# A change to a kernel

A Trainium2 kernel in raw Bass for eight cores. Each change is traced through the code before it is run; then its result is given, and at the end why.

## The inputs

The reference program's inputs, by name, type and shape, before any split over the cores:

~~~text
x: float32 [2, 512, 128]
cond_1024: float32 [2, 128]
L0_cond_w_q: float32 [128, 128]
L0_cond_b_q: float32 [128]
L0_cond_w_k: float32 [128, 128]
L0_cond_b_k: float32 [128]
L0_cond_w_v: float32 [128, 128]
L0_cond_b_v: float32 [128]
L0_cond_w_o: float32 [128, 128]
L0_cond_b_o: float32 [128]
L0_cond_w_f1: float32 [128, 512]
L0_cond_b_f1: float32 [512]
L0_cond_w_f2: float32 [512, 128]
L0_cond_b_f2: float32 [128]
L0_cond_w_ada: float32 [128, 768]
L0_cond_b_ada: float32 [768]
L0_ffn_wqkv: float32 [2, 128, 1536]
L0_ffn_q_scale: float32 [2, 64]
L0_ffn_k_scale: float32 [2, 64]
L0_ffn_wo: float32 [2, 512, 128]
L0_ffn_ln_g: float32 [2, 128]
L0_ffn_ln_b: float32 [2, 128]
L0_ffn_w1: float32 [2, 128, 682]
L0_ffn_b1: float32 [2, 682]
L0_ffn_w2: float32 [2, 341, 128]
L0_ffn_b2: float32 [2, 128]
~~~

## The kernel

This version passes the check below. Parts that the changes do not touch are left out, as marked.

~~~python
import math
from contextlib import ExitStack
import concourse.bass as bass
from concourse import mybir
F32 = mybir.dt.float32
F16 = mybir.dt.float16
BF16 = mybir.dt.bfloat16
I32 = mybir.dt.int32
ALU = mybir.AluOpType
ACT = mybir.ActivationFunctionType
AXX = mybir.AxisListType.X
P = 128
CORES_PER_BATCH = 4
WARM = 14
WIN = 64
QK_SCALE = 8.0
HALO = 2 * (WIN + 2)
EPS = 1e-7
MAX_TANH = 0.99998998641967773438
MAX_ARTANH = 0.5 * math.log((1 + MAX_TANH) / (1 - MAX_TANH))
EXP_SCALE_BITS = 12
RSQRT_MAGIC = 0x5F1A3FF9
RSQRT_A1, RSQRT_B1 = -3.1810379028320312, 2.9611756801605225
RSQRT_A2, RSQRT_B2 = -0.677375078201294, 0.9602981805801392
SMALL_NORM = 1 / 32
SMALL_RATIO = math.atanh(SMALL_NORM) / SMALL_NORM
# ... lines 27 to 45 left out
def adaln_ffn_kernel(nc, x, ada_pack, eye_pack, pre_pack, post_pack, local_pack, layer_pack, out):
    S, D = x.shape
    T = S // P
    TQ = LOCAL_TILES
# ... lines 50 to 62 left out
    with ExitStack() as ctx:
        def sb(name, shape, dt=F32):
            return ctx.enter_context(nc.sbuf_tensor(name, shape, dt))
        bank = ctx.enter_context(nc.psum_tensor("bank", [P, 8, 512], F32))
        def bk(i, n=512, at=0):
            return bank[:, i, at:at + n]
# ... lines 69 to 91 left out
        shift = parts["shift"].rearrange("p (k m) -> p k m", k=3)
        wqkv = [parts["wqkv", l] for l in range(DEPTH)]
        wqk_half = [parts["wqk_half", l] for l in range(DEPTH)]
        wo = [parts["wo", l].rearrange("p (c n) -> p c n", n=D) for l in range(DEPTH)]
        w1 = [parts["w1", l] for l in range(DEPTH)]
        w2 = [parts["w2", l].rearrange("p (c n) -> p c n", n=D) for l in range(DEPTH)]
        b1 = [parts["b1", l].rearrange("p (k c) -> p k c", k=2) for l in range(DEPTH)]
        ln = [parts["ln", l] for l in range(DEPTH)]
        b2 = [parts["b2", l] for l in range(DEPTH)]
        eye_h = sb("eye_h", [P, P], F16)
        eye_b = sb("eye_b", [P, P], BF16)
        mask_b = sb("mask_b", [P, NW, P], BF16)
        ones_col = sb("ones_col", [P, 1])
        warm = sb("warm", [P, P], F16)
        room = sb("room", [P, 9 * 1024])
        def carve(at, pattern, dt=F32, **sizes):
            n = math.prod(sizes.values()) // (4 // mybir.dt.size(dt))
            a = room[:, at[0]:at[0] + n]
            at[0] += n
            return (a if dt == F32 else a.bitcast(dt)).rearrange(f"p ({pattern}) -> p {pattern}", **sizes)
        in_attention, in_layers = [0], [0]
        x_in = sb("x_in", [P, T, D])
        cond_rep = sb("cond_rep", [P, P])
        ada_col = sb("ada_col", [P, 2])
        ada_row = sb("ada_row", [P, 4, D])
        bn6 = sb("bn6", [P, T, 12])
        mean_var = sb("mean_var", [P, T, 2])
        sml = sb("sml", [P, 32, T])
# ... lines 120 to 122 left out
        xn = sb("xn", [P, T, D])
# ... lines 124 to 161 left out
        v_loc = sb("v_loc", [P, NW, LH, LD + 1])
        q_loc = sb("q_loc", [P, PAIRS, QN])
        k_loc = sb("k_loc", [P, PAIRS, SQ])
        less_max = sb("less_max", [P, NW, PAIRS])
        less_logit = sb("less_logit", [P, NW, PAIRS])
        p_loc = sb("p_loc", [P, NW, PAIRS, P])
        pT_loc = sb("pT_loc", [P, NW, PAIRS, P])
        o_den = sb("o_den", [P, NW, PAIRS])
        o_loc = sb("o_loc", [P, NW, PAIRS, LD])
# ... lines 171 to 177 stand in the diff
        ls_mm lmax_s lp_s lpT_mm lpT_act lpT_dve lpv_mm lo_s loT_mm loT_s lwo_mm lx1_s lsh_mm lhn_s lhT_mm lhT_act lhT_dve lg_mm la_mm lgate_s lff_s lf2_mm""".split()
        q = {n: ctx.enter_context(nc.semaphore(n)) for n in names}
        ADA, ROW, XT, NORMS = 7, 0, (6, 1), 7
        QKV = (2, 3, 4, 5)
        IDLE = 5
        KT, QT = (0, 2, 4, 5), (6, 7)
        TURN, HEADS_T = 6, 5
        WO, H2T, Z, ZN, Z2 = 7, 4, (0, 1, 2, 3), (6, 7), (4, 5)
        of_tile = [range(4 * t, 4 * t + 4) for t in range(TQ)]
        each = lambda i: [of_tile[t][i] for t in range(TQ)]
# ... lines 188 to 192 left out
        F_GATE, F_HID, F_UP, F_OUT, F_HT = each(0), each(1), each(2), each(2), each(3)
# ... lines 194 to 196 left out
        def twice(a):
            return a.rearrange("p t h d -> p (t h) d").unsqueeze(2).to_broadcast([P, a.shape[1] * H, 2, HD])
# ... lines 199 to 213 left out
                sp.dma_start(out[t * P:(t + 1) * P, :], x_layer[:, DEPTH, t, :]).then_inc(q["out_s"], 16)
            sp.wait_ge(q["out_s"], 16 * TQ)
        @block.gpsimd
        def _(pool):
            pool_v = nc.gpsimd
            pool_v.memset(q_pad[:, :, :, :].rearrange("p g j t -> p (g j t)").bitcast(I32), 0).then_inc(q["zero_s"], 1)
            pool_v.memset(v_aug[:, :, :, :], 0.0).then_inc(q["zero_s"], 1)
            pool.wait_ge(q["zero_s"], 2)
# ... lines 222 to 232 stand in the diff
                to = u_kv[:, t, :, :, :].rearrange("p i h d -> p (i h d)")
                pool_v.tensor_tensor(to, to, b_kvq[:, 0:2 * D], ALU.add).then_inc(q["u_pool"], 1)
            pool.wait_ge(q["zero_s"], 3)
            pool.wait_ge(q["head_s"], 1)
            kv_f = factor[:, 0:2 * T * H].rearrange("p (t i h) -> p t i h", t=T, i=2)
            for t in range(T):
                pool_v.tensor_tensor(v_aug[:, t, :, 0:HD], u_kv[:, t, 1, :, :],
                                     kv_f[:, t, 1, :].unsqueeze(2).to_broadcast([P, H, HD]), ALU.mult).then_inc(q["v_s"], 1)
            pool.wait_ge(q["high_s"], 3)
            ks = four(k_split[:, T // 2:])
            pool_v.tensor_tensor(ks[:, :, 1:4:2, :], twice(k_f[:, T // 2:]), ks[:, :, 0:3:2, :], ALU.subtract).then_inc(q["late_split_s"], 1)
            pool.wait_ge(q["local_in"], 16)
            for l in range(DEPTH):
                for x in range(2):
# ... lines 247 to 252 stand in the diff
                    pool_v.tensor_tensor(k_rot[:, r, :], k_terms[:, r, 0, :], k_terms[:, r, 1, :], ALU.add).then_inc(q["lkrot_s"], 1)
                for r in range(PAIRS):
                    pool.wait_ge(q["lqterms_s"], l * PAIRS + r + 1)
                    pool_v.tensor_tensor(q_loc[:, r, :], q_terms[:, r, 0, :], q_terms[:, r, 1, :], ALU.add).then_inc(q["lqrot_s"], 1)
                for t in range(TQ):
                    half = slice(WIN, P) if t == 0 else slice(0, WIN)
# ... lines 259 to 264 stand in the diff
            def stay_awake(spare, n):
                for _ in range(n):
                    mm(bk(spare), warm[:, :], warm[:, :].unsqueeze(1).to_broadcast([P, 4, P]), start=True, stop=True)
            pe.wait_ge(q["warm_s"], 1)
            stay_awake(QKV[0], WARM)
            pe.wait_ge(q["ada_in"], 16)
            for k in range(2):
                last = mm(bank[:, ADA, k:k + 1], w_ada[:, k * D:(k + 1) * D], parts["cond"], start=True, stop=True)
            last.then_inc(q["ada_mm"], 1)
            pe.wait_ge(q["cond_rep_s"], 1)
            mm(bk(ROW), cond_rep[:, :], w_ada[:, 2 * D:6 * D], start=True, stop=True).then_inc(q["ada_mm"], 1)
            stay_awake(QKV[0], 6)
            pe.wait_ge(q["eye_in"], 16)
            for t in range(T):
                pe.wait_ge(q["xn_s"], t + 1)
                tr(bank[:, XT[t // 2], t % 2 * P:(t % 2 + 1) * P], xn[:, t, :], eye_f).then_inc(q["xT_mm"], 1)
            pe.wait_ge(q["pre_in"], 16)
            def project_in(t):
                pe.wait_ge(q["hT_s"], t // 2 + 1)
                n = 3 * D if t < TQ else 2 * D
                mm(bk(QKV[t], n), hT[:, t * P:(t + 1) * P], w_kvq[:, 0:n], start=True, stop=True).then_inc(q["qkv_mm"], 1)
            project_in(0)
            for i, half in enumerate((1, 0)):
                pe.wait_ge(q["hsq_s"], i + 1)
                for t in range(half * T // 2, (half + 1) * T // 2):
                    last = mm(bank[:, NORMS, 16 + t:17 + t], hT_sq[:, t * P:(t + 1) * P], ones_col[:, :], start=True, stop=True)
            last.then_inc(q["hn_mm"], 1)
            for t in range(1, T):
                project_in(t)
            for step, n in ((1, 6), (TQ, 21)):
                pe.wait_ge(q["u_s"], step)
                stay_awake(XT[0], n)
            pe.wait_ge(q["head_s"], 1)
            stay_awake(XT[0], 10)
            pe.wait_ge(q["eyes"], 1)
            for split, to, n, done in ((q_split, QT, TQ, "qT_mm"), (k_split, KT, T, "kT_mm")):
                for t in range(n):
                    if t < T // 2:
                        pe.wait_ge(q["split_s"], 1 if split is q_split else 2)
                    else:
                        pe.wait_ge(q["late_split_s"], 1)
                    for g in range(G):
                        last = tr(bank[:, to[t], :].bitcast(F16)[:, g * P:(g + 1) * P],
                                  split[:, t, 4 * g:4 * g + 4, :, :].rearrange("p a b c -> p (a b c)"), eye_h[:, :])
                    last.then_inc(q[done], 1)
                stay_awake(XT[1], 2 if split is q_split else 4)
            def scores(n):
# ... lines 312 to 321 left out
                for hp in range(2):
                    two = slice(64 * hp, 64 * hp + 64)
                    last = mm(bk(2 * (n % 2) + hp, 2 * width), k_T[two, g, kt * P:(kt + 1) * P],
                              q_pad[two, g, 2 * hp:2 * hp + 2, first:first + width], start=True, stop=True)
                last.then_inc(q["scores_mm"], 1)
            def weigh(n):
# ... lines 328 to 330 left out
                if n == 0:
                    pe.wait_ge(q["v_s"], T)
                if kt == 0 and u >= 2:
                    pe.wait_ge(q["oraw_s"], u - 1)
                for j in range(4):
                    last = mm(bank[32 * j:32 * j + 32, 4 + u % 2, 0:width], v_aug[:, kt, 4 * g + j, :],
# ... lines 337 to 368 left out
            pe.wait_ge(q["tanh_in"], 1)
            stay_awake(IDLE, 24)
            pe.wait_ge(q["ln_num"], 2)
            stay_awake(IDLE, 24)
            for t in range(TQ):
                pe.wait_ge(q["h2_s"], t + 1)
                last = tr(bank[:, H2T, t * P:(t + 1) * P], xn[:, t, :], eye_f)
# ... lines 376 to 384 left out
            def z_norm(c):
                pe.wait_ge(q["zsq_s"], c + 1)
                for t in range(TQ):
                    last = mm(bk(ZN[t], 1), z_sq[:, c, t * P:(t + 1) * P], ones_col[:, :], start=(c == 0), stop=(c == FC - 1))
# ... lines 389 to 398 left out
            pe.wait_ge(q["tanh_in"], 2)
# ... lines 400 to 408 left out
            def keys(l, r):
# ... lines 410 to 413 left out
                for i, w in enumerate((wqkv, wqk_half)):
                    last = mm(bk(L_K[r], SQ, i * SQ), w[l][:, INNER + r * P:INNER + (r + 1) * P], hs_T[:, :], start=True, stop=True)
                last.then_inc(q["lk_mm"], 1)
            def queries(l, r):
                for i, w in enumerate((wqkv, wqk_half)):
# ... lines 419 to 423 left out
            def key_norms(l):
                pe.wait_ge(q["lkterms_s"], l * PAIRS + L_K.index(L_KN) + 1)
                for r in range(PAIRS):
                    pe.wait_ge(q["lksq_s"], l * PAIRS + r + 1)
                    for c in range(SQ // WIN):
                        last = mm(bank[32 * c:32 * c + 32, L_KN, 0:WIN], gather[:, r, :], k_sq[:, r, c * WIN:(c + 1) * WIN],
                                  start=(r == 0), stop=(r == PAIRS - 1), skip_group_check=True)
                last.then_inc(q["lkn_mm"], 1)
            def query_norms(l):
                for r in range(PAIRS):
                    pe.wait_ge(q["lqsq_s"], l * PAIRS + r + 1)
                    for c in range(P // 32):
                        at = min(c, NW - 1) * WIN
                        last = mm(bank[32 * c:32 * c + 32, L_KN, WIN:2 * WIN], gather[:, r, :], q_sq[:, r, at:at + WIN],
# ... lines 438 to 447 left out
            def query_scales(l):
                pe.wait_ge(q["lkterms_s"], l * PAIRS + L_K.index(L_QI) + 1)
                for a in range(2):
                    last = mm(bank[WIN * a:WIN * a + WIN, L_QI, 0:NW * PAIRS], qk_inv[:, WIN:2 * WIN], pick[:, a, :],
                              start=True, stop=True, skip_group_check=True)
                last.then_inc(q["lpick_mm"], 1)
            def window_mask(l, j):
# ... lines 455 to 458 left out
                mm(bk(W_S[j]), eye_b[:, :], mask_b[:, j, :].unsqueeze(1).to_broadcast([P, PAIRS, P]), start=True, stop=False)
            def window_scores(l, j):
                pe.wait_ge(q["lqrot_s"], (l + 1) * PAIRS)
                pe.wait_ge(q["lkeys_s"], l * SQ // WIN + j + 2)
                for r in range(PAIRS):
                    for a in range(2):
                        head = slice(WIN * a, WIN * a + WIN)
                        last = mm(bank[head, W_S[j], r * P:(r + 1) * P], q_loc[head, r, j * WIN:(j + 1) * WIN],
                                  k_loc[head, r, j * WIN:j * WIN + P], start=False, stop=(r == PAIRS - 1))
                last.then_inc(q["ls_mm"], 1)
            def window_transpose(l, j):
                for r in range(PAIRS):
                    pe.wait_ge(q["lp_s"], (l * NW + j) * PAIRS + r + 1)
                    last = tr(bank[:, W_PT[j], r * P:(r + 1) * P], p_loc[:, j, r, :], eye_f)
                last.then_inc(q["lpT_mm"], 1)
            def window_values(l, j):
# ... lines 475 to 482 left out
                for r in range(PAIRS):
                    for a in range(2):
                        last = mm(bank[WIN * a:WIN * a + WIN, W_PV[j], r * (LD + 1):(r + 1) * (LD + 1)],
# ... lines 486 to 488 left out
            def window_out(l, j):
                pe.wait_ge(q["lo_s"], l * NW + j + 1)
                for r in range(2):
                    last = tr(bank[:, W_OT[j], r * P:(r + 1) * P],
# ... lines 493 to 500 left out
            def shifted(l, t):
                pe.wait_ge(q["lx1_s"], l * TQ + t + 1)
                x_b = x_between[:, l]
                last = mm(bk(F_UP[t], 64), shift[:, t, :], x_b[:, t, 64:D], start=True, stop=(t == 0), skip_group_check=True)
                if t:
                    last = mm(bk(F_UP[t], 64), shift[:, 2, :], x_b[:, t - 1, 64:D], start=False, stop=True, skip_group_check=True)
                last.then_inc(q["lsh_mm"], 1)
            def norm_T(l, t):
                pe.wait_ge(q["lhn_s"], l * TQ + t + 1)
                tr(bk(F_HT[t], P), xn[:, t, :], eye_f).then_inc(q["lhT_mm"], 1)
            def up(l, t, to, at, done):
                pe.wait_ge(q[("lhT_act", "lhT_dve")[t]], l + 1)
                for c, (c0, cn) in enumerate(HC):
                    last = mm(bank[0:cn, to[t], c * P:(c + 1) * P], w1[l][:, at + c0:at + c0 + cn], hT[:, t * P:(t + 1) * P], start=True, stop=True)
                last.then_inc(q[done], 1)
            def down(l, t):
                for c, (c0, cn) in enumerate(HC):
# ... lines 518 to 564 left out
        def _(act):
            ac = nc.scalar.activation
            def logs(step, n):
                act.wait_ge(q["ln_num"], step)
                ac(sml[:, 2, 0:n], sml[:, 0, 0:n], ACT.Ln, bias=ones_col[:, 0:1], scale=1.0)
                ac(sml[:, 3, 0:n], sml[:, 0, 0:n], ACT.Ln, bias=ones_col[:, 0:1], scale=-1.0).then_inc(q["ln_den"], 1)
            def tanh(step):
                act.wait_ge(q["tanh_in"], step)
                ac(sml[:, 9, 0:TQ], sml[:, 8, 0:TQ], ACT.Tanh).then_inc(q["tanh_s"], 1)
            nc.scalar.preload_act_table(ACT.Ln)
            logs(1, T)
            act.wait_ge(q["ada_s"], 1)
            act.wait_ge(q["xT_mm"], T)
            for half in (1, 0):
                if half == 0:
                    act.wait_ge(q["hT_s"], 1)
                ac(hT_sq[:, half * S // 2:(half + 1) * S // 2], bk(XT[half], S // 2), ACT.Square,
                   scale=ada_col[:, 1:2], bias=ada_col[:, 0:1]).then_inc(q["hsq_s"], 1)
            act.wait_ge(q["cut_s"], 1)
            for t in range(TQ, T):
                act.wait_ge(q["qkv_mm"], t + 1)
                ac(u_kv[:, t, :, :, :].rearrange("p i h d -> p (i h d)"), bk(QKV[t], 2 * D), ACT.Copy, scale=sml[:, 7, t:t + 1]).then_inc(q["ucut_s"], 1)
            for t in range(T):
                if t < TQ:
                    act.wait_ge(q["u_s"], t + 1)
                else:
                    act.wait_ge(q["u_pool"], t - TQ + 1)
                if t < TQ:
                    ac(u_sq[:, t, 2 * D:], u_q[:, t, :, :].rearrange("p h d -> p (h d)"), ACT.Square)
                ac(u_sq[:, t, 0:2 * D], u_kv[:, t, :, :, :].rearrange("p i h d -> p (i h d)"), ACT.Square).then_inc(q["usq_s"], 1)
            nc.scalar.preload_act_table(ACT.Exp)
            act.wait_ge(q["kq_f_s"], 1)
            ac(four(q_split)[:, :, 0:2, :], twice(q_f), ACT.Copy).then_inc(q["high_s"], 1)
            for half in range(T // 2):
                ts_ = slice(2 * half, 2 * half + 2)
                act.wait_ge(q["kq_f_s"], 2 + half)
                ac(four(k_split[:, ts_])[:, :, 0:3:2, :], twice(k_f[:, ts_]), ACT.Copy).then_inc(q["high_s"], 1)
# ... lines 602 to 609 left out
            for n in range(NS):
# ... lines 611 to 614 left out
                ac(probs[:, n % 3, :, 0:width], bank[:, 2 * (n % 2):2 * (n % 2) + 2, 0:width], ACT.Exp,
                   scale=2.0 ** (-2 * EXP_SCALE_BITS) / math.sqrt(HD)).then_inc(q["probs_s"], 1)
            act.wait_ge(q["gated_s"], TQ)
            for t in range(TQ):
                last = ac(junk_act[:, t, :], bank[:, WO, t * P:(t + 1) * P], ACT.Square, accum_out=sml[:, 10, t:t + 1])
# ... lines 620 to 628 left out
            for t in range(TQ):
                last = ac(junk_act[:, 2 + t, :], a_sb[:, t, :], ACT.Square, accum_out=sml[:, 10, t:t + 1])
# ... lines 631 to 662 left out
            def gate(l, t):
                act.wait_ge(q["lg_mm"], l * TQ + t + 1)
                for c, (c0, cn) in enumerate(HC):
                    ac(gate_T[0:cn, c, t * P:(t + 1) * P], bank[0:cn, F_GATE[t], c * P:(c + 1) * P], ACT.Gelu,
# ... lines 667 to 690 left out
        def _(dve):
            v = nc.vector
            chain = [0]
            def mark(ins):
                chain[0] += 1
                ins.then_inc(q["dve_step"], 1)
                return chain[0]
            def after(step):
                dve.wait_ge(q["dve_step"], step)
            def link(ins):
                after(mark(ins))
            def tt(o, a, b, op):
                link(v.tensor_tensor(o, a, b, op))
            def ts(o, a, s1, op0, s2=None, op1=ALU.bypass):
                link(v.tensor_scalar(o, a, s1, s2, op0, op1))
            def stt(o, a, sc, b, op0, op1):
                link(v.scalar_tensor_tensor(o, a, sc, b, op0, op1))
            def rsqrt_parts(y, a, meanwhile=()):
                n = math.prod(a.shape[1:])
                like = a.shape[1:]
                f, u, w = (root[:, i, 0:n] if len(like) == 1 else root[:, i, 0:n].rearrange("p (k t) -> p k t", k=like[0]) for i in range(3))
                ts(y.bitcast(I32), a.bitcast(I32), -0.5, ALU.mult, float(RSQRT_MAGIC), ALU.add)
                if n == TQ:
                    for t in range(TQ):
                        last = v.scalar_tensor_tensor(f[:, t:t + 1], y[:, t:t + 1], y[:, t:t + 1], a[:, t:t + 1], ALU.mult, ALU.mult)
                    link(last)
                else:
                    tt(f, y, y, ALU.mult)
                    tt(f, f, a, ALU.mult)
                for step in meanwhile:
                    step()
                v.scalar_tensor_tensor(u, f, RSQRT_A1, f, ALU.add, ALU.mult)
                stt(w, f, RSQRT_A2, f, ALU.add, ALU.mult)
                return u, w
            def rsqrt(y, a, meanwhile=()):
# ... lines 726 to 748 stand in the diff
                    if written:
                        after(written[t])
                    steps.append(mark(v.bn_stats(bn6[:, t, 0:6], src[:, t, :])))
                for t in range(n):
                    after(steps[t])
                    steps[t] = mark(v.bn_aggr(mean_var[:, t, :], bn6[:, t, 0:6]))
                return steps
            def inverse_std(n, step, moments_at, meanwhile=None):
                r = lambda k: sml[:, k, 0:n]
                K = 2 * SMALL_RATIO
                for t in range(n):
                    after(moments_at[t])
# ... lines 761 to 772 stand in the diff
                stt(r(6), r(6), 1e-6, r(6), ALU.mult, ALU.mult)
                if meanwhile:
                    meanwhile()
                dve.wait_ge(q["ln_den"], step)
                tt(r(5), r(2), r(3), ALU.subtract)
# ... lines 778 to 785 stand in the diff
            moments_at = moments(x_in, T)
            def adaln_columns():
                dve.wait_ge(q["ada_mm"], 1)
                tt(ada_col[:, :], bk(ADA, 2), parts["b_ada"][:, 0:2], ALU.add)
                v.tensor_scalar(ada_col[:, 1:2], ada_col[:, 1:2], 1.0, None, ALU.add).then_inc(q["ada_s"], 1)
            inverse_std(T, 1, moments_at)
            for t in range(T):
                v.tensor_scalar(xn[:, t, :], x_in[:, t, :], mean_var[:, t, 0:1], sml[:, 4, t:t + 1], ALU.subtract, ALU.mult).then_inc(q["xn_s"], 1)
            adaln_columns()
            dve.wait_ge(q["ada_s"], 1)
            for half in range(2):
                dve.wait_ge(q["xT_mm"], (half + 1) * T // 2)
                if half:
                    dve.wait_ge(q["hsq_s"], 1)
                v.tensor_scalar(hT[:, half * S // 2:(half + 1) * S // 2], bk(XT[half], S // 2), ada_col[:, 1:2], ada_col[:, 0:1],
                                ALU.mult, ALU.add).then_inc(q["hT_s"], 1)
            dve.wait_ge(q["ada_mm"], 2)
            dve.wait_ge(q["pre_in"], 16)
# ... lines 804 to 811 stand in the diff
            def head_squares(t):
                dve.wait_ge(q["usq_s"], t + 1)
                last = v.tensor_reduce(kv2[:, t, :, :].rearrange("p i h -> p (i h)"), u_sq[:, t, 0:2 * D].rearrange("p (h d) -> p h d", d=HD), AXX, ALU.add)
                if t < TQ:
                    last = v.tensor_reduce(q2[:, t, :], u_sq[:, t, 2 * D:].rearrange("p (h d) -> p h d", d=HD), AXX, ALU.add)
                return last
            for t in range(TQ):
                dve.wait_ge(q["qkv_mm"], t + 1)
                f = sml[:, 7, t:t + 1]
                if t < TQ:
                    v.scalar_tensor_tensor(u_q[:, t, :, :].rearrange("p h d -> p (h d)"), bk(QKV[t], D, 2 * D), f, b_kvq[:, 2 * D:], ALU.mult, ALU.add)
                v.scalar_tensor_tensor(u_kv[:, t, :, :, :].rearrange("p i h d -> p (i h d)"), bk(QKV[t], 2 * D), f, b_kvq[:, 0:2 * D],
                                       ALU.mult, ALU.add).then_inc(q["u_s"], 1)
            for t in range(T):
                last = head_squares(t)
            link(last)
            link(v.tensor_reduce(norm2[:, n_heads:], norm2[:, 0:n_heads].rearrange("p (i h) -> p i h", h=H), AXX, ALU.add))
            ts(norm2[:, :], norm2[:, :], EPS * EPS, ALU.max)
            rsqrt(factor[:, :], norm2[:, :])
            ts(factor[:, n_heads:], factor[:, n_heads:], RATIO * MAX_ARTANH, ALU.mult, RATIO, ALU.min)
            hf = factor[:, 0:n_heads].rearrange("p (i h) -> p i h", h=H)
            v.scalar_tensor_tensor(hf, hf, MAX_ARTANH, factor[:, n_heads:].unsqueeze(2).to_broadcast([P, n_all, H]),
                                   ALU.mult, ALU.min).then_inc(q["head_s"], 1)
            dve.wait_ge(q["head_s"], 1)
            kv_f = factor[:, 0:2 * T * H].rearrange("p (t i h) -> p t i h", t=T, i=2)
            q_ff = factor[:, 2 * T * H:n_heads].rearrange("p (t h) -> p t h", t=TQ)
            v.scalar_tensor_tensor(q_f[:, :, :, :].rearrange("p t h d -> p (t h) d"), u_q[:, :, :, :].rearrange("p t h d -> p (t h) d"),
                                   2.0 ** EXP_SCALE_BITS, q_ff.rearrange("p t h -> p (t h)").unsqueeze(2).to_broadcast([P, TQ * H, HD]),
                                   ALU.mult, ALU.mult).then_inc(q["kq_f_s"], 1)
            for half in range(T // 2):
                for t in (2 * half, 2 * half + 1):
                    last = v.scalar_tensor_tensor(k_f[:, t, :, :], u_kv[:, t, 0, :, :], 2.0 ** EXP_SCALE_BITS,
                                                  kv_f[:, t, 0, :].unsqueeze(2).to_broadcast([P, H, HD]), ALU.mult, ALU.mult)
                last.then_inc(q["kq_f_s"], 1)
            dve.wait_ge(q["high_s"], 1)
            qs = four(q_split)
            v.tensor_tensor(qs[:, :, 2:4, :], twice(q_f), qs[:, :, 0:2, :], ALU.subtract).then_inc(q["split_s"], 1)
            dve.wait_ge(q["high_s"], 2)
            ks = four(k_split[:, 0:2])
            v.tensor_tensor(ks[:, :, 1:4:2, :], twice(k_f[:, 0:2]), ks[:, :, 0:3:2, :], ALU.subtract).then_inc(q["split_s"], 1)
# ... lines 852 to 869 left out
            for u, (g, first, width) in enumerate(UNITS):
# ... lines 871 to 880 left out
                link(v.reciprocal(over, results[:, :, :, HD]))
                v.tensor_tensor(o_tok[:, tiles, 4 * g:4 * g + 4, :], results[:, :, :, 0:HD],
                                over.unsqueeze(3).to_broadcast([P, width // P, 4, HD]), ALU.mult).then_inc(q["otok_s"], 1)
            heads_T(1)
            def mobius_step(a, i_gate, x_old, x_new, step, signal=None):
                r = lambda k: sml[:, k, 0:TQ]
                for t in range(TQ):
                    if step == 2:
                        dve.wait_ge(q["a_s"], t + 1)
                    v.tensor_tensor(w_sb[:, t, :], a[:, t, :], ada_row[:, i_gate, :], ALU.mult).then_inc(q["gated_s"], 1)
                for t in range(TQ):
                    dve.wait_ge(q["gated_s"], (step - 1) * TQ + t + 1)
                    for i, (k, b) in enumerate(((11, w_sb[:, t, :]), (12, x_old[:, t, :]))):
                        last = v.tensor_tensor_reduce(out=junk[:, 2 * t + i, :], in0=w_sb[:, t, :], in1=b, scale=1.0, scalar=0.0,
                                                      op0=ALU.mult, op1=ALU.add, accum_out=sml[:, k, t:t + 1])
                link(last)
# ... lines 897 to 912 stand in the diff
                v.tensor_tensor(r(11), r(9), r(9), ALU.mult)
                of_w = mark(v.tensor_tensor(r(15), r(19), r(9), ALU.mult))
                dots = [mark(v.tensor_scalar(col(16, t), col(9, t), col(12, t), 1.0, ALU.mult, ALU.add)) for t in range(TQ)]
                for t in range(TQ):
                    after(dots[t])
                    under = mark(v.scalar_tensor_tensor(col(18, t), col(11, t), col(13, t), col(16, t), ALU.mult, ALU.add))
                v.tensor_tensor(r(14), r(16), r(11), ALU.add)
                after(of_w)
                terms = [mark(v.tensor_scalar(w_sb[:, t, :], w_sb[:, t, :], col(15, t), None, ALU.mult)) for t in range(TQ)]
                after(under)
                ts(r(18), r(18), EPS, ALU.max)
                v.reciprocal(r(20), r(18))
                sums = []
                for t in range(TQ):
                    after(terms[t])
                    sums.append(mark(v.scalar_tensor_tensor(w_sb[:, t, :], x_old[:, t, :], col(14, t), w_sb[:, t, :], ALU.mult, ALU.add)))
                steps = []
                for t in range(TQ):
                    after(sums[t])
                    last = v.tensor_scalar(x_new[:, t, :], w_sb[:, t, :], col(20, t), None, ALU.mult)
                    if signal:
                        last.then_inc(q[signal], 1)
# ... lines 935 to 940 left out
            def centre():
                for t in range(TQ):
                    v.scalar_tensor_tensor(xn[:, t, :], x_mid[:, t, :], mean_var[:, t, 0:1], ada_row[:, 2, :], ALU.subtract, ALU.mult)
            inverse_std(TQ, 2, moments_at, centre)
            shifted = [mark(v.scalar_tensor_tensor(xn[:, t, :], xn[:, t, :], sml[:, 4, t:t + 1], ada_row[:, 1, :], ALU.mult, ALU.add))
                       for t in range(TQ)]
            for t in range(TQ):
                after(shifted[t])
# ... lines 949 to 964 stand in the diff
            mobius_step(a_sb[:, :, :], 3, x_mid, x_layer[:, 0], 2, "x_s")
            step_of = [0] * TQ
            def done(t, ins):
                step_of[t] = mark(ins)
            def ready(t):
                after(step_of[t])
            scratch = lambda t, i, n: root[:, i, WIN * t:WIN * t + n]
            def guess(t, y, a):
                ready(t)
                done(t, v.tensor_scalar(y.bitcast(I32), a.bitcast(I32), -0.5, float(RSQRT_MAGIC), ALU.mult, ALU.add))
            def quadratics(t, n):
                ready(t)
                f, u, w = (scratch(t, i, n) for i in range(3))
                v.scalar_tensor_tensor(u, f, RSQRT_A1, f, ALU.add, ALU.mult)
                done(t, v.scalar_tensor_tensor(w, f, RSQRT_A2, f, ALU.add, ALU.mult))
            def first_quadratic(t, y, n):
                ready(t)
                u = scratch(t, 1, n)
                done(t, v.scalar_tensor_tensor(u, u, RSQRT_B1, y, ALU.add, ALU.mult))
            def second_quadratic(t, y, n):
                ready(t)
                done(t, v.scalar_tensor_tensor(y, scratch(t, 2, n), RSQRT_B2, scratch(t, 1, n), ALU.add, ALU.mult))
# ... lines 987 to 997 left out
            def square_of_guess(t, y, n):
                ready(t)
                done(t, v.tensor_tensor(scratch(t, 0, n), y, y, ALU.mult))
            def miss_of_guess(t, a, n):
                ready(t)
                done(t, v.tensor_tensor(scratch(t, 0, n), scratch(t, 0, n), a, ALU.mult))
            def lengths(l):
# ... lines 1005 to 1007 left out
                done(0, v.tensor_scalar(qk_norm[:, :], bk(L_KN, n), 1e-24, None, ALU.max))
                guess(0, qk_inv[:, :], qk_norm[:, :])
                square_of_guess(0, qk_inv[:, :], n)
                miss_of_guess(0, qk_norm[:, :], n)
                quadratics(0, n)
                first_quadratic(0, qk_inv[:, :], n)
                ready(0)
                v.scalar_tensor_tensor(qk_inv[:, :], scratch(0, 2, n), RSQRT_B2, scratch(0, 1, n), ALU.add, ALU.mult).then_inc(q["lqkinv_s"], 1)
# ... lines 1016 to 1024 left out
            def window_max(l, j):
                dve.wait_ge(q["ls_mm"], l * NW + j + 1)
                S4 = bk(W_S[j]).rearrange("p (r c) -> p r c", r=PAIRS)
                link(v.tensor_reduce(less_max[:, j, :], S4, AXX, ALU.max, negate=True))
# ... lines 1029 to 1033 left out
            def window_normalise(l, j):
                dve.wait_ge(q["lpv_mm"], l * NW + j + 1)
                O4 = bk(W_PV[j], PAIRS * (LD + 1)).rearrange("p (r d) -> p r d", r=PAIRS)
                link(v.reciprocal(o_den[:, j, :], O4[:, :, LD]))
                v.tensor_tensor(o_loc[:, j, :, :], O4[:, :, 0:LD], o_den[:, j, :].unsqueeze(2).to_broadcast([P, PAIRS, LD]),
                                ALU.mult).then_inc(q["lo_s"], 1)
            col = lambda k, t: sml[:, k, t:t + 1]
            def add_attention(l, t):
                dve.wait_ge(q["lwo_mm"], l * TQ + t + 1)
                v.tensor_tensor(x_between[:, l, t, :], x_layer[:, l, t, :], bk(W_WO[t], P, 3 * P), ALU.add).then_inc(q["lx1_s"], 1)
            def early_features(l, t):
                dve.wait_ge(q["lx1_s"], l * TQ + t + 1)
                v.bn_stats(bn6[:, t, 0:6], x_between[:, l, t, 0:64])
                v.tensor_copy(xn[:, t, 0:64], x_between[:, l, t, 0:64])
            def late_features(l, t):
                dve.wait_ge(q["lsh_mm"], l * TQ + t + 1)
# ... lines 1050 to 1065 stand in the diff
                done(t, v.tensor_tensor(to, x_between[:, l, t, :], b2[l], ALU.add))
                if l == DEPTH - 1:
                    ready(t)
                    done(t, v.tensor_tensor(to, to, x_in[:, t, :], ALU.add))
            def gated(l, t):
                dve.wait_ge(q["la_mm"], l * TQ + t + 1)
                for c, (c0, cn) in enumerate(HC):
                    dve.wait_ge(q["lgate_s"], (l * TQ + t) * NH + c + 1)
                    to = gate_T[0:cn, c, t * P:(t + 1) * P]
                    v.scalar_tensor_tensor(to, bank[0:cn, F_HID[t], c * P:(c + 1) * P], b1[l][0:cn, 0, c:c + 1], to,
                                           ALU.add, ALU.mult).then_inc(q["lff_s"], 1)
            def add_feed_forward(l, t):
                ready(t)
                to = x_layer[:, l + 1, t, :]
# ... lines 1080 to 1086 stand in the diff
                    key_terms(l, r)
                for r in range(PAIRS):
                    query_terms(l, r)
                lengths(l)
                for c in range(SQ // WIN):
                    unit_keys(l, c)
                query_scales(l)
                window_max(l, 0)
                window_max(l, 1)
                window_max(l, 2)
                for j in range(2):
                    window_probs_T(l, j)
                for j in range(NW):
                    window_normalise(l, j)
                add_attention(l, 0)
# ... lines 1102 to 1124 stand in the diff
                v.tensor_scalar(hT[:, P:SQ], bk(F_HT[1], P), ln[l][:, 0:1], ln[l][:, 1:2], ALU.mult, ALU.add).then_inc(q["lhT_dve"], 1)
                residual(l, 1)
                gated(l, 0)
                gated(l, 1)
                add_feed_forward(l, 0)
                add_feed_forward(l, 1)
def _constants(first, S):
    import numpy as np
    f = np.float32
# ... lines 1134 to 1140 left out
    power = (t - S // 2) / f(WIN // 2)
    sc = (base[None, :] ** power[:, None]).astype(f)
# ... lines 1143 to 1172 left out
def kernel(**inputs):
# ... lines 1174 to 1179 left out
    B, S, D = x.shape
# ... lines 1181 to 1224 left out
    args = [nc.dram_tensor(f"in_{n}", maps[0][n].shape, _mybir.dt.from_np(maps[0][n].dtype), kind="ExternalInput").ap()
# ... lines 1226 to 1229 left out
    out = [results[i]["out_0"][n_local - n:] for i, n in enumerate(own)]
    return np.concatenate(out).reshape(B, S, D)
~~~

## The check

Each version is built for the chip and then run in the instruction-level simulator with its race detector on. The run must end, and the outputs must be finite and agree with the reference within bounds. A version can fail by a data race, a semaphore race, a deadlock, NaN or inf, wrong values, a read of memory that it has not written, or a refusal by the build. The simulator fills memory that was never written with NaN and refuses most reads of bytes that still belong to an earlier tile.

## Change 1, to the kernel above

~~~diff
--- before.py
+++ after.py
@@ -171,7 +171,7 @@
         oT_loc = sb("oT_loc", [P, TQ, 2, 2, P])
         gate_T = sb("gate_T", [P, NH, SQ])
         names = """warm_s x_in_s ada_in eye_in pre_in post_in local_in layer_in_0 layer_in_1 out_s eyes zero_s
-        cond_rep_s ada_mm ada_s dve_step ln_num ln_den xn_s xT_mm hT_s hsq_s hn_mm cut_s ucut_s u_pool qkv_mm u_s usq_s head_s v_s kq_f_s high_s split_s late_split_s
+        cond_rep_s ada_mm ada_s dve_step ln_num ln_den xn_s xT_mm hT_s hsq_s hn_mm square_s root_s lvar_s lstd_s cut_s ucut_s u_pool qkv_mm u_s usq_s head_s v_s kq_f_s high_s split_s late_split_s
         qT_mm kT_mm qT_act qT_dve kT_act kT_dve scores_mm probs_s pv_mm oraw_s oturn_mm otok_s oT_mm oT_s wo_mm asq_s gated_s tanh_in tanh_s a_s
         h2_s h2T_mm h2T_s z_mm z_s zsq_s zn_mm z2_mm x_s rope_s
         lT_mm lT_act lT_dve lk_mm lq_mm lv_mm lksq_s lqsq_s lkterms_s lqterms_s lkrot_s lqrot_s lkn_mm lqn_mm lqkinv_s lkb_mm lkeys_s lpick_mm lqinv_s lv_s lvmid_s
@@ -222,11 +222,19 @@
             pool_v.memset(v_aug[:, :, :, HD:HD + 1], RATIO).then_inc(q["zero_s"], 1)
             pool_v.memset(oT_loc[:, 0, :, :, :], 0.0).then_inc(q["zero_s"], 1)
             pool_v.memset(v_loc[:, :, :, LD:LD + 1], 1.0).then_inc(q["zero_s"], 1)
+            def few_roots(y, a, power):
+                pool_v.tensor_scalar(y, a, power, None, ALU.pow).then_inc(q["root_s"], 1)
+            pool.wait_ge(q["square_s"], 1)
+            few_roots(sml[:, 4, 0:T], sml[:, 1, 0:T], 0.5)
             pool.wait_ge(q["ada_in"], 16)
             pool_v.tensor_copy(cond_rep[:, :], parts["cond"].to_broadcast([P, P])).then_inc(q["cond_rep_s"], 1)
             pool.wait_ge(q["eye_in"], 16)
             pool_v.tensor_copy(eye_h[:, :], eye_f).then_inc(q["eyes"], 1)
             pool_v.tensor_copy(eye_b[:, :], eye_f).then_inc(q["eyes"], 1)
+            pool.wait_ge(q["square_s"], 2)
+            few_roots(sml[:, 4, 0:T], sml[:, 1, 0:T], -0.5)
+            pool.wait_ge(q["square_s"], 3)
+            few_roots(sml[:, 7, 0:T], sml[:, 6, 0:T], -0.5)
             pool.wait_ge(q["pre_in"], 16)
             for t in range(TQ, T):
                 pool.wait_ge(q["ucut_s"], t - TQ + 1)
@@ -247,6 +255,17 @@
                     for k in range(2):
                         pool_v.tensor_scalar(rope_l[l][x][:, k, :], rope[x][:, k, :], scales[:, l, 2 * x + k:2 * x + k + 1], None,
                                              ALU.mult).then_inc(q["rope_s"], 1)
+            pool.wait_ge(q["square_s"], 4)
+            few_roots(sml[:, 16:18, 0:TQ], sml[:, 14:16, 0:TQ], -0.5)
+            pool.wait_ge(q["square_s"], 5)
+            few_roots(sml[:, 4, 0:TQ], sml[:, 1, 0:TQ], 0.5)
+            pool.wait_ge(q["square_s"], 6)
+            few_roots(sml[:, 4, 0:TQ], sml[:, 1, 0:TQ], -0.5)
+            for step in (7, 8):
+                pool.wait_ge(q["square_s"], step)
+                few_roots(sml[:, 7, 0:TQ], sml[:, 6, 0:TQ], -0.5)
+            pool.wait_ge(q["square_s"], 9)
+            few_roots(sml[:, 16:18, 0:TQ], sml[:, 14:16, 0:TQ], -0.5)
             for l in range(DEPTH):
                 for r in range(PAIRS):
                     pool.wait_ge(q["lkterms_s"], l * PAIRS + r + 1)
@@ -259,6 +278,9 @@
                     pool.wait_ge(q["lqrot_s"], (l + 1) * PAIRS)
                     pool.wait_ge(q["lv_s"], l * TQ + t + 1)
                     pool_v.tensor_copy(v_loc[half, 1, :, 0:LD], v_loc[half, 2 * t, :, 0:LD]).then_inc(q["lvmid_s"], 1)
+                for t in range(TQ):
+                    pool.wait_ge(q["lvar_s"], l * TQ + t + 1)
+                    pool_v.tensor_scalar(sml[:, 5, t:t + 1], mean_var[:, t, 1:2], 1e-5, -0.5, ALU.add, ALU.pow).then_inc(q["lstd_s"], 1)
         @block.tensor
         def _(pe):
             mm, tr = nc.tensor.matmul, nc.tensor.transpose
@@ -726,23 +748,19 @@
                 u, w = rsqrt_parts(y, a, meanwhile)
                 stt(u, u, RSQRT_B1, y, ALU.add, ALU.mult)
                 stt(y, w, RSQRT_B2, u, ALU.add, ALU.mult)
-            def rsqrt_times(y, a, by, meanwhile=()):
-                u, w = rsqrt_parts(y, a, meanwhile)
-                v.scalar_tensor_tensor(u, u, RSQRT_B1, y, ALU.add, ALU.mult)
-                stt(w, w, RSQRT_B2, by, ALU.add, ALU.mult)
-                tt(y, u, w, ALU.mult)
-            def cut(y, a, signal=None):
-                u, w = rsqrt_parts(y, a)
-                v.scalar_tensor_tensor(u, u, RSQRT_B1, y, ALU.add, ALU.mult)
-                ts(w, w, RSQRT_B2, ALU.add, MAX_ARTANH, ALU.mult)
-                if a.shape[1] == TQ:
-                    for t in range(TQ):
-                        last = v.scalar_tensor_tensor(y[:, t:t + 1], u[:, t:t + 1], w[:, t:t + 1], ones_col[:, :], ALU.mult, ALU.min)
-                    link(last)
+            squares = [0]
+            def squares_out(ins):
+                squares[0] += 1
+                ins.then_inc(q["square_s"], 1)
+            def roots_in():
+                dve.wait_ge(q["root_s"], squares[0])
+            def cut(y, signal=None):
+                roots_in()
+                if signal:
+                    v.tensor_scalar(y, y, MAX_ARTANH, 1.0, ALU.mult, ALU.min).then_inc(q[signal], 1)
+                    dve.wait_ge(q[signal], 1)
                 else:
-                    tt(y, u, w, ALU.mult)
-                    v.tensor_scalar(y, y, 1.0, None, ALU.min).then_inc(q[signal], 1)
-                    dve.wait_ge(q[signal], 1)
+                    ts(y, y, MAX_ARTANH, ALU.mult, 1.0, ALU.min)
             def moments(src, n, written=None):
                 steps = []
                 for t in range(n):
@@ -761,12 +779,12 @@
                     m = mean_var[:, t, 0:1]
                     last = v.scalar_tensor_tensor(sml[:, 0, t:t + 1], m, m, mean_var[:, t, 1:2], ALU.mult, ALU.add)
                 link(last)
+                squares_out(v.tensor_scalar(r(1), r(0), float(D), SMALL_NORM ** 2, ALU.mult, ALU.max))
                 v.tensor_scalar(r(13), r(0), float(D), None, ALU.mult)
-                v.tensor_scalar(r(6), r(0), float(D), SMALL_NORM ** 2, ALU.mult, ALU.min)
-                ts(r(1), r(0), float(D), ALU.mult, SMALL_NORM ** 2, ALU.max)
-                series = (lambda: v.scalar_tensor_tensor(r(6), r(6), 3.75, r(6), ALU.add, ALU.mult),)
-                rsqrt_times(r(4), r(1), r(1), series)
-                v.tensor_scalar(r(6), r(6), -4 / 45 * K, K, ALU.mult, ALU.add)
+                ts(r(6), r(0), float(D), ALU.mult, SMALL_NORM ** 2, ALU.min)
+                v.scalar_tensor_tensor(r(6), r(6), 3.75, r(6), ALU.add, ALU.mult)
+                ts(r(6), r(6), -4 / 45 * K, ALU.mult, K, ALU.add)
+                roots_in()
                 v.tensor_scalar(r(0), r(4), MAX_TANH, None, ALU.min).then_inc(q["ln_num"], 1)
                 dve.wait_ge(q["ln_num"], step)
                 tt(r(6), r(6), r(0), ALU.mult)
@@ -778,8 +796,9 @@
                 tt(r(4), r(5), r(5), ALU.mult)
                 for t in range(n):
                     last = v.tensor_scalar(sml[:, 1, t:t + 1], sml[:, 4, t:t + 1], mean_var[:, t, 1:2], sml[:, 6, t:t + 1], ALU.mult, ALU.add)
-                link(last)
-                rsqrt_times(r(4), r(1), r(5))
+                squares_out(last)
+                roots_in()
+                tt(r(4), r(4), r(5), ALU.mult)
             v.memset(warm[:, :], 1.0).then_inc(q["warm_s"], 1)
             v.memset(ones_col[:, :], 1.0)
             dve.wait_ge(q["x_in_s"], 16)
@@ -804,8 +823,8 @@
             tt(ada_row[:, :, :].rearrange("p k d -> p (k d)"), bk(ROW), parts["b_row"], ALU.add)
             v.tensor_scalar(ada_row[:, 2, :], ada_row[:, 2, :], 1.0, None, ALU.add)
             dve.wait_ge(q["hn_mm"], 1)
-            ts(sml[:, 6, :], bk(NORMS, T, 16), EPS * EPS, ALU.max)
-            cut(sml[:, 7, :], sml[:, 6, :], "cut_s")
+            squares_out(v.tensor_scalar(sml[:, 6, :], bk(NORMS, T, 16), EPS * EPS, None, ALU.max))
+            cut(sml[:, 7, :], "cut_s")
             norms = lambda a: a[:, 0:n_heads]
             kv2 = norm2[:, 0:2 * T * H].rearrange("p (t i h) -> p t i h", t=T, i=2)
             q2 = norm2[:, 2 * T * H:n_heads].rearrange("p (t h) -> p t h", t=TQ)
@@ -897,16 +916,12 @@
                 dve.wait_ge(q["asq_s"], step)
                 two = lambda k: sml[:, k:k + 2, 0:TQ]
                 col = lambda k, t: sml[:, k, t:t + 1]
-                ts(two(14), two(10), EPS * EPS, ALU.max)
-                complement = (lambda: v.tensor_scalar(r(19), r(13), -1.0, 1.0, ALU.mult, ALU.add),)
-                u, w = rsqrt_parts(two(16), two(14), complement)
-                v.scalar_tensor_tensor(u, u, RSQRT_B1, two(16), ALU.add, ALU.mult)
-                v.tensor_scalar(r(20), w[:, 0, :], RSQRT_B2, MAX_ARTANH, ALU.add, ALU.mult)
-                stt(r(21), w[:, 1, :], RSQRT_B2, r(15), ALU.add, ALU.mult)
-                v.tensor_tensor(r(20), r(20), u[:, 0, :], ALU.mult)
-                v.tensor_tensor(r(21), r(21), u[:, 1, :], ALU.mult)
-                stt(r(17), w[:, 1, :], RSQRT_B2, u[:, 1, :], ALU.add, ALU.mult)
-                v.scalar_tensor_tensor(r(8), r(20), 1.0, r(21), ALU.min, ALU.mult).then_inc(q["tanh_in"], 1)
+                squares_out(v.tensor_scalar(two(14), two(10), EPS * EPS, None, ALU.max))
+                v.tensor_scalar(r(19), r(13), -1.0, 1.0, ALU.mult, ALU.add)
+                roots_in()
+                v.tensor_scalar(r(20), r(16), MAX_ARTANH, 1.0, ALU.mult, ALU.min)
+                tt(r(21), r(15), r(17), ALU.mult)
+                v.tensor_tensor(r(8), r(20), r(21), ALU.mult).then_inc(q["tanh_in"], 1)
                 v.scalar_tensor_tensor(r(12), r(12), 2.0, r(17), ALU.mult, ALU.mult)
                 tt(r(19), r(19), r(17), ALU.mult)
                 dve.wait_ge(q["tanh_s"], step)
@@ -949,16 +964,16 @@
                 last = v.tensor_tensor_reduce(out=junk[:, 4 + t, :], in0=xn[:, t, :], in1=xn[:, t, :], scale=1.0, scalar=0.0,
                                               op0=ALU.mult, op1=ALU.add, accum_out=sml[:, 6, t:t + 1])
             link(last)
-            ts(sml[:, 6, 0:TQ], sml[:, 6, 0:TQ], EPS * EPS, ALU.max)
-            cut(sml[:, 7, 0:TQ], sml[:, 6, 0:TQ])
+            squares_out(v.tensor_scalar(sml[:, 6, 0:TQ], sml[:, 6, 0:TQ], EPS * EPS, None, ALU.max))
+            cut(sml[:, 7, 0:TQ])
             for t in range(TQ):
                 v.tensor_scalar(xn[:, t, :], xn[:, t, :], sml[:, 7, t:t + 1], None, ALU.mult).then_inc(q["h2_s"], 1)
             for c in range(FC):
                 dve.wait_ge(q["z_mm"], c + 1)
                 v.tensor_scalar(z_T[:, c, :], bk(Z[c], SQ), b_f1[:, c:c + 1], None, ALU.add).then_inc(q["z_s"], 1)
             dve.wait_ge(q["zn_mm"], 1)
-            ts(sml[:, 6, 0:TQ], bank[:, ZN[0]:ZN[-1] + 1, 0], EPS * EPS, ALU.max)
-            cut(sml[:, 7, 0:TQ], sml[:, 6, 0:TQ])
+            squares_out(v.tensor_scalar(sml[:, 6, 0:TQ], bank[:, ZN[0]:ZN[-1] + 1, 0], EPS * EPS, None, ALU.max))
+            cut(sml[:, 7, 0:TQ])
             dve.wait_ge(q["z2_mm"], 1)
             for t in range(TQ):
                 v.scalar_tensor_tensor(a_sb[:, t, :], bk(Z2[t], D), sml[:, 7, t:t + 1], b_f2, ALU.mult, ALU.add).then_inc(q["a_s"], 1)
@@ -1050,16 +1065,11 @@
                 done(t, v.bn_stats(bn6[:, t, 6:12], bk(F_UP[t], 64)))
             def moments_of(t):
                 ready(t)
-                done(t, v.bn_aggr(mean_var[:, t, :], bn6[:, t, :]))
-                v.tensor_copy(xn[:, t, 64:D], bk(F_UP[t], 64))
-            def variance(t):
-                ready(t)
-                done(t, v.tensor_scalar(col(1, t), mean_var[:, t, 1:2], 1e-5, None, ALU.add))
-            def miss(t):
-                ready(t)
-                done(t, v.scalar_tensor_tensor(scratch(t, 0, 1), col(5, t), col(5, t), col(1, t), ALU.mult, ALU.mult))
+                v.bn_aggr(mean_var[:, t, :], bn6[:, t, :]).then_inc(q["lvar_s"], 1)
+                done(t, v.tensor_copy(xn[:, t, 64:D], bk(F_UP[t], 64)))
             def centre_and_scale(l, t):
                 ready(t)
+                dve.wait_ge(q["lstd_s"], l * TQ + t + 1)
                 v.tensor_scalar(xn[:, t, :], xn[:, t, :], mean_var[:, t, 0:1], col(5, t), ALU.subtract, ALU.mult).then_inc(q["lhn_s"], 1)
             def residual(l, t):
                 to = x_layer[:, l + 1, t, :]
@@ -1080,7 +1090,6 @@
                 dve.wait_ge(q["lf2_mm"], l * TQ + t + 1)
                 v.tensor_tensor(to, to, bk(F_OUT[t], D, SQ), ALU.add).then_inc(q["x_s"], 1)
             dve.wait_ge(q["rope_s"], 4 * DEPTH)
-            one = 1
             for l in range(DEPTH):
                 second_tokens(l)
                 for r in range(PAIRS):
@@ -1102,23 +1111,11 @@
                 early_features(l, 0)
                 late_features(l, 0)
                 moments_of(0)
-                variance(0)
-                guess(0, col(5, 0), col(1, 0))
-                miss(0)
+                centre_and_scale(l, 0)
                 add_attention(l, 1)
                 early_features(l, 1)
-                quadratics(0, one)
-                first_quadratic(0, col(5, 0), one)
                 late_features(l, 1)
-                second_quadratic(0, col(5, 0), one)
                 moments_of(1)
-                variance(1)
-                centre_and_scale(l, 0)
-                guess(1, col(5, 1), col(1, 1))
-                miss(1)
-                quadratics(1, one)
-                first_quadratic(1, col(5, 1), one)
-                second_quadratic(1, col(5, 1), one)
                 centre_and_scale(l, 1)
                 residual(l, 0)
                 dve.wait_ge(q["lhT_mm"], (l + 1) * TQ)
~~~

### Trace

1. Hunks in order.
- Names: adds `square_s root_s lvar_s lstd_s`.
- Pool setup: `few_roots` (a `pow` on GpSimd), with roots 1 to 3 on `sml` rows 1→4, 1→4 and 6→7.
- Pool after `rope_s`: roots 4 to 9 on rows 14:16→16:18, 1→4, 1→4, 6→7 twice, then 14:16→16:18.
- Pool layer loop: adds a `pow` from `mean_var[:, t, 1:2]` into `sml[:, 5, t]`, increments `lstd_s`.
- DVE helpers: `rsqrt_times` goes; `cut` loses its arithmetic; `squares_out` and `roots_in` arrive.
- `inverse_std`, first half: rows 0, 1, 4, 6, 13. Second half: rows 1, 4, 5.
- Three `cut` callers: rows 6 and 7.
- `mobius_step`: rows 8, 14 to 17, 19 to 21.
- Layer: `variance` and `miss` go, `moments_of` increments `lvar_s`, `centre_and_scale` waits `lstd_s`; the main order is shortened.

2. Names. Four semaphores are added against the 256 on the core, of which some are reserved. The printed name list is shorter than that. Each new name has one incrementing engine: `square_s` and `lvar_s` from DVE, `root_s` and `lstd_s` from Pool. No two engines can satisfy the same wait.

3. Count of squares. DVE calls `squares_out` twice in `inverse_std(T, 1, ...)` (1, 2), once for `cut_s` (3), once in the first `mobius_step` (4), twice in `inverse_std(TQ, 2, ...)` (5, 6), once for `h2` (7), once for `zn_mm` (8), once in `mobius_step(..., 2, "x_s")` (9). Pool waits for 1, 2, 3, 4, 5, 6, then `for step in (7, 8)`, then 9. The rows agree at each number: 4 and 9 use 14:16, 7 and 8 use row 6. `roots_in` waits `root_s` at `squares[0]`, which is read while the program is traced, so the values are 1 to 9 in turn. The count closes.

4. Does Pool's fixed order close a cycle? Root 1 needs only the moments of `x_in`. After it comes `cond_rep_s`, which PE needs for `ada_mm` 2. Root 2 needs `ln_den` 1, which ACT gives after `ln_num` 1, itself after root 1. Root 3 needs `hn_mm`, which needs `hsq_s`, `hT_s` and `pre_in`; none waits on a later Pool instruction, since `cond_rep_s` and `eyes` are earlier. ACT's `ucut_s` follows `cut_s`, which follows root 3, and Pool waits `ucut_s` only after root 3. Root 4 comes after Pool's `v_s` and late split, which the attention needs first, and after Pool's rope; DVE waits `rope_s` only after square 9. No cycle appears in the printed lines.

5. First half of `inverse_std`, values. Old `rsqrt_times(r(4), r(1), r(1), ...)` gives a square root; new root 1 uses power 0.5. The row 6 series keeps `(x + 3.75) * x`, then `-4/45 * K` and `+ K`. The values agree if the steps are ordered.

6. Is that order enforced? The new lines are:
`ts(r(6), r(0), float(D), ALU.mult, SMALL_NORM ** 2, ALU.min)`
`v.scalar_tensor_tensor(r(6), r(6), 3.75, r(6), ALU.add, ALU.mult)`
`ts(r(6), r(6), -4 / 45 * K, ALU.mult, K, ALU.add)`
The first goes through `link`, so the second reads a finished row. The second is a bare `v.` call: no `then_inc`, no `after`. The third reads and rewrites the same `[P, T]` row as the next DVE instruction. The `after` inside its `ts` comes behind the third instruction, because `link(ins)` is `after(mark(ins))`; it waits for the third, not before it. Nothing stands between the second's write and the third's read.

7. Does engine order cover that pair? The Trainium skill's VectorE page warns that its DRAIN does not make a same-engine read-after-write safe: without a semaphore between two consecutive DVE ops, stale reads were measured. The deleted version had the same bare `scalar_tensor_tensor` as `series`, but `rsqrt_parts` ran it in `meanwhile`, followed by a bare quadratic and a linked `stt(w, ...)`. That link waited for a later DVE step before the reader of row 6 was issued. The removed `rsqrt_times` took that wait along. The pair is therefore an unordered read and write of `sml[:, 6, 0:T]`. It recurs in the second call with `0:TQ`.

8. Could Pool's root wait stand in? `roots_in()` is issued after the third instruction. It orders root 1 with `r(0)`, not the second instruction with the third. The suspicion stays open as a finding.

9. Second half of `inverse_std`. `tt(r(4), r(5), r(5), ...)` is linked, the per-tile writes of row 1 are independent, and the last carries `square_s`. Pool then overwrites row 4, whose DVE readers are that last instruction and ones before it on the FIFO engine. `tt(r(4), r(4), r(5), ...)` follows `roots_in()`. This place is ordered.

10. `cut`. Each caller sends row 6 with `squares_out`, `cut` waits for the root, then `ts` links or the `signal` wait follows. The formula is min(MAX_ARTANH / norm, 1), as before. In the `h2` caller `link(last)` precedes the in-place maximum.

11. `mobius_step`. `r(20)` is a bare write, followed by linked `tt(r(21), r(15), r(17), ...)`, after which `r(8)` reads both: the later link covers the earlier write. `r(12)` is bare, then linked `tt(r(19), ...)`. `r(15) * r(17)` gives the root of the squared norm, as before.

12. Layer. `ready(t)` precedes `bn_aggr`; its completion raises `lvar_s`; Pool reads `mean_var` and writes `sml[:, 5, t]`; DVE waits `lstd_s` at `l * TQ + t + 1` and also `ready(t)` for the copy. Pool processes t = 0 then 1 in each layer, matching DVE. The prior `lvmid_s` waits depend on q and v, which come before attention, so no cycle appears.

13. Operands of `pow` on GpSimd: all are SBUF rows, none PSUM. The Trainium skill does not say whether that ALU operation is admitted there; this leaves a small chance of a refusal.

14. Ranking. The certain missing wait on row 6 is met in the first `inverse_std`, before most other work. The passing code guards such adjacent pairs by `link`, `after` or a signal wherever printed. The forecast is a data race on `sml[:, 6, 0:T]` between the bare `scalar_tensor_tensor` and the `ts` behind it; a build refusal of `pow` is the lesser possibility.

Verdict before the run: it fails with a data race (chance of passing: 7 in 100).

### Result

The version was refused by the build.

~~~text
AssertionError: tensor_scalar on nc.gpsimd: op0=pow and op1=bypass must each be one of bypass, add, subtract, mult, max, min, is_equal, is_gt, is_ge, is_le, is_lt, the Pool engine's TENSOR_SCALAR op set (neuron-cc: NCC_IXCG966 "Instruction engine check failed (Pool)"; a bit-vector op pair is a Vector-engine-only form there, NCC_IBIR766). not_equal and the bit-vector ops run on nc.vector.tensor_scalar; divide, pow, mod and abs_max on neither engine's tensor_scalar
  line 1225, in kernel: adaln_ffn_kernel(nc, *args)
  line 216, in adaln_ffn_kernel: @block.gpsimd
  line 228, in _: few_roots(sml[:, 4, 0:T], sml[:, 1, 0:T], 0.5)
  line 226, in few_roots: pool_v.tensor_scalar(y, a, power, None, ALU.pow).then_inc(q["root_s"], 1)
~~~

## Trying a fix

Step 13 left this refusal as a small chance. The message names `op0=pow` on `nc.gpsimd`: line 228 calls `few_roots`, whose `tensor_scalar` at line 226 carries `ALU.pow`, outside the listed Pool set. The layer's `tensor_scalar` with `op1` `ALU.pow` is the same slip, not yet reached. Moving the instruction to the Vector engine would not help, since neither engine's form takes `pow`. A repair has to form the roots on Pool from `mult` and `add`, with its own scratch and a wait between dependent steps; the removed guess and quadratics supply the arithmetic. Step 6's bare write of row 6 lies behind the refusal and needs `stt`.

~~~diff
--- before.py
+++ after.py
@@ -171,6 +171,7 @@
         oT_loc = sb("oT_loc", [P, TQ, 2, 2, P])
         gate_T = sb("gate_T", [P, NH, SQ])
+        pool_root = sb("pool_root", [P, 3, 2, T])
         names = """warm_s x_in_s ada_in eye_in pre_in post_in local_in layer_in_0 layer_in_1 out_s eyes zero_s
-        cond_rep_s ada_mm ada_s dve_step ln_num ln_den xn_s xT_mm hT_s hsq_s hn_mm square_s root_s lvar_s lstd_s cut_s ucut_s u_pool qkv_mm u_s usq_s head_s v_s kq_f_s high_s split_s late_split_s
+        cond_rep_s ada_mm ada_s dve_step pool_step ln_num ln_den xn_s xT_mm hT_s hsq_s hn_mm square_s root_s lvar_s lstd_s cut_s ucut_s u_pool qkv_mm u_s usq_s head_s v_s kq_f_s high_s split_s late_split_s
         qT_mm kT_mm qT_act qT_dve kT_act kT_dve scores_mm probs_s pv_mm oraw_s oturn_mm otok_s oT_mm oT_s wo_mm asq_s gated_s tanh_in tanh_s a_s
         h2_s h2T_mm h2T_s z_mm z_s zsq_s zn_mm z2_mm x_s rope_s
@@ -223,6 +224,23 @@
             pool_v.memset(oT_loc[:, 0, :, :, :], 0.0).then_inc(q["zero_s"], 1)
             pool_v.memset(v_loc[:, :, :, LD:LD + 1], 1.0).then_inc(q["zero_s"], 1)
-            def few_roots(y, a, power):
-                pool_v.tensor_scalar(y, a, power, None, ALU.pow).then_inc(q["root_s"], 1)
+            pool_steps = [0]
+            def pool_link(ins):
+                pool_steps[0] += 1
+                ins.then_inc(q["pool_step"], 1)
+                pool.wait_ge(q["pool_step"], pool_steps[0])
+            def few_roots(y, a, power, signal="root_s"):
+                n = a.shape[-1]
+                f, u, w = (pool_root[:, i, 0, 0:n] if len(a.shape) == 2 else pool_root[:, i, :, 0:n] for i in range(3))
+                pool_link(pool_v.tensor_scalar(y.bitcast(I32), a.bitcast(I32), -0.5, float(RSQRT_MAGIC), ALU.mult, ALU.add))
+                pool_link(pool_v.tensor_tensor(f, y, y, ALU.mult))
+                pool_link(pool_v.tensor_tensor(f, f, a, ALU.mult))
+                for part, inner, outer in ((u, RSQRT_A1, RSQRT_B1), (w, RSQRT_A2, RSQRT_B2)):
+                    pool_link(pool_v.tensor_scalar(part, f, inner, None, ALU.add))
+                    pool_link(pool_v.tensor_tensor(part, part, f, ALU.mult))
+                    pool_link(pool_v.tensor_scalar(part, part, outer, None, ALU.add))
+                pool_link(pool_v.tensor_tensor(u, u, y, ALU.mult))
+                if power > 0:
+                    pool_link(pool_v.tensor_tensor(w, w, a, ALU.mult))
+                pool_v.tensor_tensor(y, u, w, ALU.mult).then_inc(q[signal], 1)
             pool.wait_ge(q["square_s"], 1)
             few_roots(sml[:, 4, 0:T], sml[:, 1, 0:T], 0.5)
@@ -281,5 +299,6 @@
                 for t in range(TQ):
                     pool.wait_ge(q["lvar_s"], l * TQ + t + 1)
-                    pool_v.tensor_scalar(sml[:, 5, t:t + 1], mean_var[:, t, 1:2], 1e-5, -0.5, ALU.add, ALU.pow).then_inc(q["lstd_s"], 1)
+                    pool_link(pool_v.tensor_scalar(sml[:, 1, t:t + 1], mean_var[:, t, 1:2], 1e-5, None, ALU.add))
+                    few_roots(sml[:, 5, t:t + 1], sml[:, 1, t:t + 1], -0.5, "lstd_s")
         @block.tensor
         def _(pe):
@@ -783,5 +802,5 @@
                 v.tensor_scalar(r(13), r(0), float(D), None, ALU.mult)
                 ts(r(6), r(0), float(D), ALU.mult, SMALL_NORM ** 2, ALU.min)
-                v.scalar_tensor_tensor(r(6), r(6), 3.75, r(6), ALU.add, ALU.mult)
+                stt(r(6), r(6), 3.75, r(6), ALU.add, ALU.mult)
                 ts(r(6), r(6), -4 / 45 * K, ALU.mult, K, ALU.add)
                 roots_in()
~~~

Every Pool operation in the roots is now `mult` or `add`, every dependent pair waits on `pool_step`, and only the last write raises `root_s` or `lstd_s`, so the counts stay. Row 6 is linked. The scratch adds 24 floats per partition. The main new risk is the int32 view in Pool's `tensor_scalar` with a fractional immediate, which may be refused or converted differently; a lesser one is a race that the refusal hid. Chance of passing: 72 in 100.

The patched version passed the check.

The run confirms that the build takes the roots as `mult` and `add` and that the values stay within bounds; the patched version was not run on a chip. The patch cures the refusal but gives up the single-instruction root: 11 or 12 Pool instructions replace it. The `stt` hunk was not tested alone. "A repair has to form the roots on Pool from `mult` and `add`" is too strong: the message limits `tensor_scalar` only. "the removed guess and quadratics": their layer calls for the variance root were removed; the helpers remain, and `lengths` still calls them.

## Why change 1 failed

The rule that decides the case comes from the build's own assertion on `tensor_scalar`: both operations must be in the engine's set, and `bypass` is, while `pow` is not. Before the change the roots ran on DVE as a magic-number guess and two quadratics, made of `mult` and `add`, so the question never arose. Since the build refuses the version, no program exists and nothing reaches a chip.

The trace in hindsight. Step 13 saw the risk and weighed it too low, as "a small chance of a refusal". The operation was new on that engine. The printed Pool code gives its `tensor_scalar` only `ALU.mult`, and `pow` appears nowhere in the printed kernel before the change. Those lines could raise the doubt; the full list of allowed operations comes only from the message.

Step 14 then ranked a fault of execution above a refusal, although a build refusal is always met first.

Steps 6 and 7 describe a real gap: the bare `v.scalar_tensor_tensor(r(6), r(6), 3.75, r(6), ...)` has no wait before its reader. The old kernel had linked steps in between. The patched version replaces it with a linked `stt`, so it does not have this gap; no run shows the race itself, because the refused version was never executed.

Step 12 passed the layer's order and did not test its `ALU.pow` line for legality.

To carry over. When a change puts an ALU operation into `tensor_scalar` on GpSimd that the kernel never used there, check both op0 and op1 against that engine's allowed set for that instruction before tracing order, because a refusal comes before any race.
